# A change to a kernel

A Trainium2 kernel in Tile for eight cores. Each change is traced through the code before it is run; then its result is given, and at the end why.

## The inputs

From the reference program:

~~~python
kernel_name = 'mk_seq_preln_d2_jaxref_r4_9938b0'
~~~

The reference program's inputs, by name, type and shape, before any split over the cores:

~~~text
L0_attn_x: bfloat16 [4, 1024, 256]
L0_attn_W_qkv: bfloat16 [256, 768]
L0_attn_W_out: bfloat16 [256, 256]
L0_ffn_gate_w: bfloat16 [256, 8]
L0_ffn_gate_b: bfloat16 [8]
L0_ffn_rw1: bfloat16 [8, 256, 512]
L0_ffn_rb1: bfloat16 [8, 512]
L0_ffn_rw2: bfloat16 [8, 256, 512]
L0_ffn_rb2: bfloat16 [8, 512]
L0_ffn_rw3: bfloat16 [8, 512, 256]
L0_ffn_rb3: bfloat16 [8, 256]
L0_ffn_sw1: bfloat16 [2, 256, 512]
L0_ffn_sb1: bfloat16 [2, 512]
L0_ffn_sw2: bfloat16 [2, 256, 512]
L0_ffn_sb2: bfloat16 [2, 512]
L0_ffn_sw3: bfloat16 [2, 512, 256]
L0_ffn_sb3: bfloat16 [2, 256]
L1_attn_wq: bfloat16 [256, 256]
L1_attn_bq: bfloat16 [256]
L1_attn_wk: bfloat16 [256, 256]
L1_attn_bk: bfloat16 [256]
L1_attn_wv: bfloat16 [256, 256]
L1_attn_bv: bfloat16 [256]
L1_attn_wo: bfloat16 [256, 256]
L1_attn_bo: bfloat16 [256]
L1_attn_gamma: bfloat16 [256]
L1_attn_beta: bfloat16 [256]
L1_ffn_gate_w: bfloat16 [256, 8]
L1_ffn_experts: bfloat16 [8, 256, 256]
~~~

## The kernel

This version passes the check below. Parts that the changes do not touch are left out, as marked.

~~~python
import numpy as np
import ml_dtypes
import concourse.bass as bass
import concourse.tile as tile
from concourse import mybir
F32 = mybir.dt.float32
BF = mybir.dt.bfloat16
F16 = mybir.dt.float16
I32 = mybir.dt.int32
ALU = mybir.AluOpType
ACT = mybir.ActivationFunctionType
AX = mybir.AxisListType
P = 128
D = 256
NT = 4
RLMAX = 1e20
NB = 2
def input_shard_spec():
    return {}
def _tables():
    k = np.arange(64)[:, None]
    q = np.arange(128)[None, :]
    rel = q - k
    m = np.where((rel >= 0) & (rel <= 63), 0.0, -30000.0).astype(np.float32)
    m = np.concatenate([m, m], 0)
    mm = np.stack([m, m], 1)
    halo = np.stack([mm if c % 2 == 1 else np.stack([np.full_like(m, -30000.0), m], 1) for c in range(8)])
    m = mm
    sel = np.zeros((24, 8, 128), np.float32)
    for r in range(24):
        sel[r, r % 8, :] = 1.0
    iota8 = np.tile(np.arange(1, 9, dtype=np.float32)[None], (128, 1))
    c = np.arange(192)[None, :]
    p = np.arange(128)[:, None]
    sm = np.where((c > p) & (c <= p + 64), 0.0, -1e30).astype(np.float32)
    smh = np.stack([sm if r % 2 == 1 else np.where(c < 64, -1e30, sm) for r in range(8)]).astype(np.float32)
    return m, halo, sel, iota8, sm, smh
def kernel(tc, ins, outs):
    nc = tc.nc
    out = outs[0][:, :, :]
    ins = {k: v[tuple([slice(None)] * len(v.shape))] for k, v in ins.items()}
    bf = ml_dtypes.bfloat16
    m_np, halo_np, sel_np, iota_np, sm_np, smh_np = _tables()
    d_mask = nc.inline_tensor(m_np.reshape(128, 256).astype(bf), name="tbl_mask")
    d_halo = nc.inline_tensor(halo_np.reshape(8 * 128, 256).astype(bf), name="tbl_halo")
    d_sel = nc.inline_tensor(sel_np.reshape(24, 1024).astype(bf), name="tbl_sel")
    d_sm = nc.inline_tensor(sm_np.astype(bf), name="tbl_sm")
    d_smh = nc.inline_tensor(smh_np.reshape(8 * 128, 192).astype(bf), name="tbl_smh")
    d_iota = nc.inline_tensor(iota_np, name="tbl_iota")
    d_id16 = nc.inline_tensor(np.eye(128, dtype=np.float16), name="tbl_id16")
    d_idbf = nc.inline_tensor(np.eye(128, dtype=np.float32).astype(bf), name="tbl_idbf")
    pid = nc.partition_id()
    pinned = set()
    class InOrder:
        def __init__(self, name):
            self._name = name
        def __getattr__(self, op):
            call = getattr(getattr(nc, self._name), op)
            def issue(*args, **kw):
                r = call(*args, **kw)
                if self._name in pinned:
                    tc.keep_in_program_order(r)
                return r
            return issue
    te, ve, ae = InOrder("tensor"), InOrder("vector"), InOrder("scalar")
    xflat = ins["L0_attn_x"].rearrange("b s d -> (b s) d")
    with (
        tc.sbuf_pool(name="const", bufs=1) as cp,
        tc.sbuf_pool(name="act", bufs=1) as ap_,
        tc.sbuf_pool(name="work", bufs=3) as wp,
    ):
        cur = {}
        def ps_tile(tag, cols, name, dtype=F32):
            pool, spec = cur["p"]
            n, width = spec[tag]
            return pool.tile([P, width * (2 if dtype in (BF, F16) else 1)], dtype, tag=tag, bufs=n, name=name)
        def big(name="big", dtype=F32):
            return ps_tile("S", 0, name, dtype)
        def fp(name="f", dtype=F32, cols=512):
            return ps_tile("F" if "F" in cur["p"][1] else "H", cols, name, dtype)
        def yp(name="y", dtype=F32, cols=512):
            return ps_tile("y", cols, name, dtype) if "y" in cur["p"][1] else fp(name, dtype)
        def ctxp(name="ctx", dtype=F32, cols=512):
            return ps_tile("ctx" if "ctx" in cur["p"][1] else "S", cols, name, dtype)
        def hp(name):
            return ps_tile("H", 0, name) if "H" in cur["p"][1] else big(name)
        LAY0 = {"S": (3, 1024), "F": (1, 512), "y": (1, 512)}
        LAY1 = {"S": (2, 1024), "ctx": (1, 512), "H": (3, 512)}
        LAY3 = {"S": (2, 1536), "F": (1, 512), "ctx": (1, 512)}
        LAY2 = {"S": (2, 1024), "F": (2, 512), "y": (1, 512), "c": (1, 512)}
        x0 = ap_.tile([P, NT, D], BF, name="x0")
        xh = ap_.tile([64, D], BF, name="xh")
        wqkv = cp.tile([P, 2, 768], BF, name="wqkv")
        id16 = cp.tile([P, P], F16, name="id16")
        idbf = cp.tile([P, P], BF, name="idbf")
        mask = cp.tile([P, 2, P], BF, name="mask")
        hmask = cp.tile([P, 2, P], BF, name="hmask")
        wout = cp.tile([P, 2, D], BF, name="wout")
        nc.scalar.dma_start(out=wqkv[:], in_=ins["L0_attn_W_qkv"].rearrange("(k p) n -> p k n", p=P))
        nc.sync.dma_start(out=x0[:], in_=xflat[bass.ds(pid * 512, 512), :].rearrange("(t p) d -> p t d", p=P))
        nc.sync.dma_start(out=xh[:], in_=xflat[bass.ds((pid // 2) * 1024 + 448, 64), :])
# ... lines 102 to 106 left out
        gw0 = cp.tile([P, 2, 8], BF, name="gw0")
        nc.sync.dma_start(out=gw0[:], in_=ins["L0_ffn_gate_w"].rearrange("(k p) n -> p k n", p=P))
        gb0 = cp.tile([P, 8], BF, name="gb0")
        nc.sync.dma_start(out=gb0[:], in_=ins["L0_ffn_gate_b"].unsqueeze(0).broadcast_to([P, 8]))
        brow = cp.tile([80, P], BF, name="brow")
# ... lines 112 to 116 left out
        for e in range(10):
            w12 = cp.tile([P, 2, 2, 512], BF, tag=f"w12_{e}", name=f"w12_{e}")
            W1.append(w12[:, 0])
            W2.append(w12[:, 1])
            W3.append(cp.tile([P, 4, D], BF, name=f"w3_{e}"))
        order = [8, 9] + list(range(8))
        b3 = cp.tile([10, D], BF, name="b3")
        for n_, e in enumerate(order):
            s, i = ("s", e - 8) if e >= 8 else ("r", e)
            nc.sync.dma_start(out=W1[e], in_=ins[f"L0_ffn_{s}w1"][i].rearrange("(k p) n -> p k n", p=P))
# ... lines 127 to 132 left out
        for n in ("wq", "wk", "wv", "wo"):
            wl1[n] = cp.tile([P, 2, D], BF, name=f"l1{n}")
            nc.sync.dma_start(out=wl1[n][:], in_=ins[f"L1_attn_{n}"].rearrange("(k p) n -> p k n", p=P))
        def bcast_row(name, key):
            t = cp.tile([P, D], BF, name=name)
            nc.sync.dma_start(out=t[:], in_=ins[key].unsqueeze(0).broadcast_to([P, D]))
            return t
# ... lines 140 to 142 left out
        bvt = cp.tile([P, P], BF, name="bvt")
# ... lines 144 to 147 left out
        gw1 = cp.tile([P, 2, 8], BF, name="gw1")
        nc.sync.dma_start(out=gw1[:], in_=ins["L1_ffn_gate_w"].rearrange("(k p) n -> p k n", p=P))
        wex = cp.tile([P, 2, 8, D], BF, name="wex")
        for k in range(2):
            nc.sync.dma_start(out=wex[:, k], in_=ins["L1_ffn_experts"][:, k * 128:(k + 1) * 128, :].rearrange("e p n -> p e n"))
        sel = cp.tile([24, 8, P], BF, name="sel")
        nc.sync.dma_start(out=sel[:], in_=d_sel[:, :].rearrange("a (b c) -> a b c", b=8))
        iota8 = cp.tile([P, 8], F32, name="iota8")
        nc.sync.dma_start(out=iota8[:], in_=d_iota[:, :])
        mhalf = cp.tile([P, 1], F32, name="mhalf")
        nc.gpsimd.memset(mhalf[:], -0.5)
        ebase = cp.tile([P, 1, 1], F32, name="ebase")
        nc.gpsimd.memset(ebase[:], float(np.e))
        onesb = cp.tile([P, 1], BF, name="onesb")
        nc.gpsimd.memset(onesb[:], 1.0)
        def issue_after(inst, ref):
            tc.add_manual_dep(inst.ins, ref.ins.name,
                              mybir.DependencyInfo(mybir.DependencyClass.NoSync, mybir.DependencyReason.DATA), reason="issue order")
        def ln_stats(src, n=P, after=None):
            st = wp.tile([P, 6], F32, tag="bnst", name="bnst")
            i_ = ve.bn_stats(out=st[:n], in_=src)
            if after is not None:
                issue_after(i_, after)
            mv = wp.tile([P, 2], F32, tag="mv", bufs=6, name="mv")
            ve.bn_aggr(out=mv[:n], in_=st[:n])
            rs2 = wp.tile([P, 1], F32, tag="rs2", bufs=6, name="rs2")
            ve.tensor_scalar(out=mv[:n, 1:2], in0=mv[:n, 1:2], scalar1=1e-5, scalar2=None, op0=ALU.add)
            nc.gpsimd.tensor_tensor(out=rs2[:n], in0=mv[:n, 1:2], in1=mhalf[:n], op=ALU.pow)
            return mv, rs2
        def ln(dst, src, n=P):
            mv, rs = ln_stats(src, n)
            ve.tensor_scalar(out=dst, in0=src, scalar1=mv[:n, 0:1], scalar2=rs[:n, 0:1],
                                    op0=ALU.subtract, op1=ALU.mult)
        def transp2(dst, src, n=P, eng=None, tile_=None):
            ps = (tile_ or fp)("tp", F16, 1024)
            for k in range(2):
                te.transpose(out=ps[:, k * 128:k * 128 + n], in_=src[:, k * 128:(k + 1) * 128], identity=id16[:n, :n])
            v = ps[:, 0:256].rearrange("p (k t) -> p k t", k=2)[:, :, 0:n]
            (eng or ve.tensor_copy)(out=dst, in_=v)
        wqp = cp.tile([P, 2, 2, 16, 32], BF, name="wqp")
        ve.memset(wqp[:].rearrange("p a b c d -> p (a b c d)").bitcast(mybir.dt.uint32), 0)
        QT = ap_.tile([P, 4, 640], F16, name="QT")
        KT = ap_.tile([P, 4, 576], F16, name="KT")
        ve.memset(QT[:, :, 0:64], 0.0)
        ve.memset(QT[:, :, 576:640], 0.0)
        Vb = ap_.tile([P, 9, 8, 34], F16, name="Vb")
# ... lines 194 to 196 left out
        x1 = ap_.tile([P, NT, D], F32, name="x1")
        def pad_wq():
            for k in range(2):
                for j in range(2):
                    ve.tensor_copy(
                        out=wqp[:, j, k, :, 0:16],
                        in_=wqkv[:, k, j * 256:(j + 1) * 256].rearrange("p (h d) -> p h d", d=16))
        rla = ap_.tile([P, 2, 64], F32, name="rla")
# ... lines 205 to 207 left out
        wgt = ap_.tile([P, NT, 10], F32, name="wgt")
        w16 = ap_.tile([P, NT, 10], F16, name="w16")
        nc.gpsimd.memset(wgt[:, :, 8:10], 0.5)
        nc.gpsimd.memset(w16[:, :, 8:10], 0.5)
        wT = ap_.tile([10, 512], F16, name="wT")
        zT = ap_.tile([P, 2, 576], F16, name="zT")
        z2T = ap_.tile([P, 2, 512], F16, name="z2T")
        oT = ap_.tile([P, 2, 512], F16, name="oT")
        bias = cp.tile([P, 80], F32, name="bias")
        def b1col(e, m):
            i = e * 4 + m if e < 8 else 64 + (e - 8) * 4 + m
            return bias[:, i:i + 1]
        biash = cp.tile([P, 80], F32, name="biash")
        def b1h(e, m):
            i = e * 4 + m if e < 8 else 64 + (e - 8) * 4 + m
            return biash[:, i:i + 1]
        def b2col(e, m):
            i = 32 + e * 4 + m if e < 8 else 72 + (e - 8) * 4 + m
            return bias[:, i:i + 1]
        def l0_proj(pad):
# ... lines 228 to 231 left out
            for (a, n, t), (mv, rs) in zip(srcs, st):
                z = wp.tile([P, D], F16, tag="z", name="z")
# ... lines 234 to 265 left out
        PT = {}
        def l0_scores(kp):
            nkb = 2 if kp < 4 else 1
            for ab in range(2):
# ... lines 270 to 272 left out
                for g2 in range(2):
                    te.matmul(psv[:, g2, 0:nkb], lhsT=idbf[:], rhs=mk[:, 0:nkb].unsqueeze(2).broadcast_to([P, nkb, 2, P]),
                                     start=True, stop=False, skip_group_check=True)
                for b in range(nkb):
                    kb = kp * 2 + b
                    for hh in range(4):
                        for g2 in range(2):
                            g = ab * 2 + g2
                            j = hh % 2
                            te.matmul(
                                psv[64 * j:64 * j + 64, g2, b, hh // 2, :],
                                lhsT=KT[32 * g:32 * g + 32, hh, kb * 64:kb * 64 + 64],
                                rhs=QT[32 * g:32 * g + 32, hh, kb * 64:kb * 64 + 128],
                                start=False, stop=True, skip_group_check=True)
                pt = wp.tile([P, 2, 2, 2, P], BF, tag="pt", bufs=6, name="pt")
                if nkb == 2:
# ... lines 289 to 306 left out
        def l0_pv_safe(t, cv):
            sm = wp.tile([P, 2, 192], F32, tag="sm", bufs=1, name="smask")
            smk = wp.tile([P, 192], BF, tag="smk", bufs=1, name="smk")
# ... lines 310 to 313 left out
            for hp in range(2):
                for g in range(4):
                    ps = fp("ss")[:, 0:384].rearrange("p (j c) -> p j c", j=2)
                    for j in range(2):
                        hh = 2 * hp + j
                        te.matmul(ps[:, j, :], lhsT=QT[32 * g:32 * g + 32, hh, 64 + t * 128:192 + t * 128],
                                         rhs=KT[32 * g:32 * g + 32, hh, t * 128:t * 128 + 192], start=True, stop=True)
                    ve.tensor_tensor(out=sm[:], in0=ps, in1=smk[:].unsqueeze(1).broadcast_to([P, 2, 192]), op=ALU.add)
                    mx_ = wp.tile([P, 2], F32, tag="smx", bufs=2, name="smx")
                    ve.reduce_max(out=mx_[:], in_=sm[:], axis=AX.X)
                    ve.tensor_scalar(out=mx_[:], in0=mx_[:], scalar1=-0.25, scalar2=None, op0=ALU.mult)
                    pq = wp.tile([P, 2, 192], BF, tag="pt", bufs=6, name="pq")
# ... lines 326 to 332 left out
                    pT = wp.tile([P, 3, P], BF, tag="pt", bufs=6, name="pT")
# ... lines 334 to 337 left out
        def l0_out(t, safe=False):
# ... lines 339 to 344 left out
            o = wp.tile([P, D], F16, tag="o", name="o")
# ... lines 346 to 357 left out
            z = wp.tile([P, D], F16, tag="z", name="z")
# ... lines 359 to 363 left out
        def ffn_gate():
            lg = wp.tile([P, NT, 8], F32, tag="lg", bufs=1, name="lg")
            top = wp.tile([P, NT, 8], F32, tag="top", bufs=1, name="top")
# ... lines 367 to 375 left out
            dl = wp.tile([P, NT, 8], F32, tag="dl", bufs=1, name="dl")
            ve.tensor_tensor(out=dl[:], in0=lg[:], in1=top[:, :, 0:1].broadcast_to([P, NT, 8]), op=ALU.subtract)
            state["gexp"] = ae.activation(out=dl[:], in_=dl[:], func=ACT.Exp)
            yield
            ssum = wp.tile([P, NT], F32, tag="ssum", bufs=1, name="ssum")
# ... lines 381 to 385 left out
            ve.tensor_copy(out=w16[:, :, 0:8], in_=wgt[:, :, 0:8])
            ve.tensor_scalar(out=wgt[:, 2:4, NB:8], in0=wgt[:, 2:4, NB:8], scalar1=0.5, scalar2=None, op0=ALU.mult)
            ps = yp("wT", F16, 1024)
            for t in range(NT):
# ... lines 390 to 392 left out
            for hf in range(2):
                ps = (yp if hf else fp)("b3")
                for t in range(2):
                    tt = hf * 2 + t
                    te.matmul(ps[:, t * 256:(t + 1) * 256], lhsT=wT[:, tt * 128:(tt + 1) * 128], rhs=b3[:], start=True, stop=True)
                xv = x1[:, 2 * hf:2 * hf + 2, :].rearrange("p t d -> p (t d)")
                ve.tensor_tensor(out=xv, in0=xv, in1=ps[:], op=ALU.add)
            yield
        def ffn_down(e, hs, n, t0):
            ps = (yp if t0 else fp)("y")
            for t in range(n):
                for m in range(4):
                    te.matmul(ps[:, t * 256:(t + 1) * 256], lhsT=hs[m][:, t0 * 128 + t * 128:t0 * 128 + (t + 1) * 128],
                                     rhs=W3[e][:, m, :], start=(m == 0), stop=(m == 3))
            return ps
        def ffn_add(e, ps, n, tt0):
            for t in range(n):
                tt = tt0 + t
                ve.scalar_tensor_tensor(out=x1[:, tt, :], in0=ps[:, t * 256:(t + 1) * 256],
                                               scalar=wgt[:, tt, e:e + 1], in1=x1[:, tt, :], op0=ALU.mult, op1=ALU.add)
        def ffn_part(experts, c0, w, silu=True, gate=None, mid=None):
            prev = None
            n = w // 256
            late = []
            def finish(e, m, ps, s, h):
                if not silu:
                    th = s
                    ve.tensor_scalar(out=th[:], in0=th[:], scalar1=1.0, scalar2=None, op0=ALU.add)
                    s = wp.tile([P, w], F32, tag="silu", bufs=3, name="s")
                    ve.scalar_tensor_tensor(out=s[:], in0=ps[:, 0:w], scalar=b1col(e, m), in1=th[:],
                                                   op0=ALU.add, op1=ALU.mult)
                ve.scalar_tensor_tensor(out=h[:], in0=ps[:, w:2 * w], scalar=b2col(e, m), in1=s[:],
                                               op0=ALU.add, op1=ALU.mult)
            for e in experts:
                hs = []
                for m in range(4):
                    ps = big("h") if w == 512 or (silu and m % 2) else hp("h")
                    for j, W in enumerate((W1[e], W2[e])):
                        for k in range(2):
                            te.matmul(ps[:, j * w:(j + 1) * w], lhsT=W[:, k, m * 128:(m + 1) * 128],
                                             rhs=z2T[:, k, c0:c0 + w], start=(k == 0), stop=(k == 1))
                    down = prev is not None and m in ((1, 2) if silu else (2, 3))
                    if down:
                        t0 = n * (m - (1 if silu else 2))
                        yps = ffn_down(*prev, n, t0) if not silu else None
                    if not silu:
                        yield
                    h = wp.tile([P, w], BF, tag="glu", bufs=8, name="h")
                    hs.append(h)
                    if silu:
                        s = wp.tile([P, w], BF, tag="silu", bufs=3, name="s")
                        i_ = ae.activation(out=s[:], in_=ps[:, 0:w], func=ACT.Silu, bias=b1col(e, m))
                        if gate is not None and prev is None and m == 0:
                            issue_after(i_, state["gexp"])
                        finish(e, m, ps, s, h)
                        if down:
                            yps = ffn_down(*prev, n, t0)
                    else:
                        s = wp.tile([P, w], F32, tag="tanh", bufs=3, name="th")
                        ae.activation(out=s[:], in_=ps[:, 0:w], func=ACT.Tanh, bias=b1h(e, m), scale=0.5)
                        late.append((e, m, ps, s, h))
                        if len(late) > 1:
                            finish(*late.pop(0))
                    if down:
                        ffn_add(prev[0], yps, n, c0 // 128 + t0)
                    if gate is not None and m == 3:
                        next(gate, None)
                    if not (e == experts[-1] and m == 3):
                        yield
                prev = (e, hs)
            for x in late:
                finish(*x)
            for i in range(2):
                ffn_add(prev[0], ffn_down(*prev, n, n * i), n, c0 // 128 + n * i)
                if mid is not None:
                    mid(c0 // 128 + i)
            yield
        bqk = cp.tile([P, 2, 16], BF, name="bqk")
        w1p = cp.tile([P, 2, 2, 16, 32], BF, name="w1p")
        xnb = ap_.tile([P, NT, D], F32, name="xnb")
        z3T = ap_.tile([P, 2, 512], F16, name="z3T")
        c1T = ap_.tile([P, 2, 512], F16, name="c1T")
        z4T = ap_.tile([P, 2, 512], F16, name="z4T")
        x3 = x1
        QL = [ap_.tile([P, 8, 2, 64], F16, name=f"Q1_{i}") for i in range(2)]
        KL = [ap_.tile([P, 8, 2, 64], F16, name=f"K1_{i}") for i in range(2)]
        VL = [ap_.tile([P, 4, 8, 17], F16, name=f"V1_{i}") for i in range(2)]
        CN = {}
        zs = {}
        state = {}
        Y = [ap_.tile([P, 8, D], F16, name=f"Y{t}") for t in range(2)]
        def l1_qk(hf, ih, j):
            dst = (QL if j == 0 else KL)[hf]
            ps = big("qk1") if state.get("first") else fp("qk1")
            for c2 in range(2):
                for i in range(4):
                    for k in range(2):
                        for g in range(4):
                            te.matmul(
                                ps[32 * g:32 * g + 32, (i * 2 + c2) * 64:(i * 2 + c2 + 1) * 64],
                                lhsT=w1p[:, j, k, c2 * 8 + ih * 4 + i, :],
                                rhs=z3T[:, k, hf * 256 + g * 64:hf * 256 + (g + 1) * 64],
                                start=(k == 0), stop=(k == 1), tile_position=(0, 32 * g))
                if c2 == 0:
                    yield
            state["ev"] = ve.tensor_tensor(
                out=dst[:, ih * 4:ih * 4 + 4],
                in0=ps[:, 0:512].rearrange("p (i c t) -> p i c t", i=4, c=2),
                in1=bqk[:, j].rearrange("p (c i) -> p i c", c=2)[:, ih * 4:ih * 4 + 4].unsqueeze(3).broadcast_to([P, 4, 2, 64]),
                op=ALU.add)
            yield
        def l1_v(hf):
            ps = fp("v1")
            for hq in range(4):
                h = hf * 4 + hq
                for c2 in range(2):
                    for k in range(2):
                        te.matmul(ps[64 * c2:64 * c2 + 64, hq * 128:(hq + 1) * 128],
                                         lhsT=z3T[:, k, h * 64:(h + 1) * 64], rhs=wl1["wv"][:, k, c2 * 128:(c2 + 1) * 128],
                                         start=(k == 0), stop=(k == 1))
            for hq in range(4):
                ve.tensor_tensor(
                    out=VL[hf][:, hq, :, 0:16],
                    in0=ps[:, hq * 128:(hq + 1) * 128].rearrange("p (i d) -> p i d", i=8),
                    in1=bvt[:].rearrange("p (i d) -> p i d", i=8), op=ALU.add)
            yield
        def l1_ln(t):
            mv, rs = ln_stats(x1[:, t, :])
            z = wp.tile([P, D], F16, tag="z", name="z")
            ve.tensor_scalar(out=z[:], in0=x1[:, t, :], scalar1=mv[:, 0:1], scalar2=rs[:, 0:1],
                                    op0=ALU.subtract, op1=ALU.mult)
            zs[t] = (z, mv, rs)
        def l1_pre(hf, wait=0):
            for _ in range(wait):
                yield
            for t in (2 * hf, 2 * hf + 1):
                transp2(z3T[:, :, t * 128:(t + 1) * 128], zs[t][0], tile_=(lambda *a: big(a[0], F16)) if state.get("first") else None,
                        eng=ae.copy if state.get("first") else None)
                yield
            yield from l1_qk(hf, 0, 0)
            yield from l1_qk(hf, 0, 1)
            state["s", hf] = True
            yield
            for t in (2 * hf, 2 * hf + 1):
                _, mv, rs = zs[t]
                i_ = ve.tensor_scalar(out=xnb[:, t, :], in0=x1[:, t, :], scalar1=mv[:, 0:1], scalar2=rs[:, 0:1],
                                             op0=ALU.subtract, op1=ALU.mult)
                issue_after(i_, state["ev"])
                nc.gpsimd.tensor_tensor(out=xnb[:, t, :], in0=xnb[:, t, :], in1=bo[:], op=ALU.add)
                nc.gpsimd.tensor_tensor(out=x1[:, t, :], in0=x1[:, t, :], in1=beta[:], op=ALU.add)
            yield from l1_v(hf)
            yield from l1_qk(hf, 1, 1)
            state["k", hf] = True
            yield from l1_qk(hf, 1, 0)
            state["q", hf] = True
        def l1_norm(hf, qh, g0, g1, cv):
            rl = rl1.rearrange("p (h t) (a i) -> p h (t a) i", h=2, a=2)[:, hf, g0:g1, qh * 4:qh * 4 + 4]
            ve.reciprocal(out=rl, in_=cv[:, g0:g1, :, 16])
            ve.tensor_tensor(out=CN[hf][:, g0:g1, qh * 4:qh * 4 + 4, :], in0=cv[:, g0:g1, :, 0:16],
                                    in1=rl.unsqueeze(3).broadcast_to([P, g1 - g0, 4, 16]), op=ALU.mult)
        def new_cn(hf):
            CN[hf] = wp.tile([P, 4, 8, 16], F16, tag="cn", bufs=2, name="cn")
        def l1_attn(hf, bg, main=None, rate=1.0):
            units = [(qh, kt, g) for qh in range(2) for kt in range(8) for g in range(4)]
            nu = 4 if main else 3
            groups = [units[i:i + nu] for i in range(0, len(units), nu)]
            ctx = {}
            acc = 0
            new_cn(hf)
            def need(key):
                while key not in state:
                    step(bg)
            def pv(grp, pt):
                for n, (qh, kt, g) in enumerate(grp):
                    first = qh not in ctx
                    if first:
                        ctx[qh] = ctxp("ctx1")[:, 0:272].rearrange("p (g i c) -> p g i c", g=4, i=4)
                    cv = ctx[qh]
                    for i in range(4):
                        te.matmul(cv[:, g, i, :], lhsT=pt[n][:, i * 128:(i + 1) * 128],
                                         rhs=VL[hf][:, g, kt, :],
                                         start=(first and i == 0), stop=(kt == 7),
                                         skip_group_check=True)
                    if kt == 7 and g == 3:
                        l1_norm(hf, qh, 0, 4, cv)
            pend = []
            for grp in groups:
                qh, kt, g = grp[-1]
                need(("s", hf))
                if kt >= 4:
                    need(("k", hf))
                if qh:
                    need(("q", hf))
                nt = 2 if nu == 4 else 3
                sp = [big("s1") for _ in range(0, len(grp), nt)]
                for n, (qh, kt, g) in enumerate(grp):
                    state["after"] = te.matmul(
                        sp[n // nt][:, n % nt * 512:(n % nt + 1) * 512],
                        lhsT=KL[hf][32 * g:32 * g + 32, kt].rearrange("p c t -> p (c t)"),
                        rhs=QL[hf][32 * g:32 * g + 32, qh * 4:qh * 4 + 4].rearrange("p i c t -> p (i c t)"),
                        start=True, stop=True)
                pts = []
                for n in range(0, len(grp), nt):
                    w = min(nt, len(grp) - n)
                    pt = wp.tile([P, 3, 512], BF, tag="pt", bufs=6, name="p1")
                    ae.activation(out=pt[:, 0:w].rearrange("p n q -> p (n q)"), in_=sp[n // nt][:, 0:w * 512], func=ACT.Exp, scale=0.25)
                    pts += [pt[:, i] for i in range(w)]
                pend.append((grp, pts))
                acc += rate
                while main and acc >= 1:
                    acc -= 1
                    step(main)
                    step(main)
                    if not main:
                        bg.append(l1_pre(1, 2))
                if len(pend) > (1 if nu == 4 else 2):
                    pv(*pend.pop(0))
                step(bg)
                if nu == 4:
                    step(bg)
            while main:
                step(main)
                if not main:
                    bg.append(l1_pre(1, 1))
            for x in pend:
                pv(*x)
        def l1_y(t, n=4, eng=ae.copy):
            for q in range(8 // n):
                ps = big("y1") if n == 4 else fp("y1")
                for e2 in range(n // 2):
                    for k in range(2):
                        i_ = te.matmul(ps[:, e2 * 512:(e2 + 1) * 512], lhsT=z4T[:, k, t * 128:(t + 1) * 128],
                                              rhs=wex[:, k, q * n + e2 * 2:q * n + e2 * 2 + 2, :].rearrange("p e n -> p (e n)"),
                                              start=(k == 0), stop=(k == 1))
                        if "after" in state:
                            issue_after(i_, state["after"])
                eng(out=Y[t][:, q * n:q * n + n, :].rearrange("p e n -> p (e n)"), in_=ps[:, 0:n * 256])
                yield
        def l1_attn_safe():
            for hf in range(2):
                new_cn(hf)
                Q1, K1, V1 = QL[hf], KL[hf], VL[hf]
                for qh in range(2):
                    cv = ctxp("ctxs")[:, 0:272].rearrange("p (g i c) -> p g i c", g=4, i=4)
                    for g, i4 in [(g, i4) for g in range(4) for i4 in range(4)]:
                        i = qh * 4 + i4
                        sp = big("ss1")
                        for n in range(2):
                            te.matmul(
                                sp[:, n * 512:(n + 1) * 512],
                                lhsT=Q1[32 * g:32 * g + 32, i].rearrange("p c t -> p (c t)"),
                                rhs=K1[32 * g:32 * g + 32, n * 4:n * 4 + 4].rearrange("p i c t -> p (i c t)"),
                                start=True, stop=True)
                        mx_ = wp.tile([P, 1], F32, tag="smx", bufs=2, name="smx1")
                        ve.reduce_max(out=mx_[:], in_=sp[:, 0:1024], axis=AX.X)
                        ve.tensor_scalar(out=mx_[:], in0=mx_[:], scalar1=-0.25, scalar2=None, op0=ALU.mult)
                        pq = wp.tile([P, 1024], BF, tag="pt", bufs=6, name="pq1")
                        ae.activation(out=pq[:], in_=sp[:, 0:1024], func=ACT.Exp, bias=mx_[:, 0:1], scale=0.25)
                        pst = fp("st1", BF)
                        for kt in range(8):
                            te.transpose(out=pst[:, kt * 128:(kt + 1) * 128], in_=pq[:, kt * 128:(kt + 1) * 128], identity=idbf[:])
                        pT = wp.tile([P, 1024], BF, tag="pt", bufs=6, name="pT1")
                        ve.tensor_copy(out=pT[:], in_=pst[:, 0:1024])
                        for kt in range(8):
                            te.matmul(cv[:, g, i4, :], lhsT=pT[:, kt * 128:(kt + 1) * 128], rhs=V1[:, g, kt, :],
                                             start=(kt == 0), stop=(kt == 7))
                    l1_norm(hf, qh, 0, 4, cv)
                for t in (2 * hf, 2 * hf + 1):
                    for _ in l1_post(t):
                        pass
            for t in range(2):
                for _ in l1_y(t):
                    pass
        def l1_post(t, eng=None):
            cn = CN[t // 2]
            yield
            ps = fp("ct", F16, 1024)
            for a in range(2):
                te.transpose(out=ps[:, a * 128:(a + 1) * 128], in_=cn[:, 2 * (t % 2) + a].rearrange("p i d -> p (i d)"), identity=id16[:])
            (eng or ve.tensor_copy)(
                out=c1T[:, :, t * 128:(t + 1) * 128].rearrange("p c (a t) -> p a c t", a=2),
                in_=ps[:, 0:256].rearrange("p (a c t) -> p a c t", a=2, c=2))
            yield
            ps2 = fp("ao1")
            for k in range(2):
                te.matmul(ps2[:, 0:D], lhsT=c1T[:, k, t * 128:(t + 1) * 128], rhs=wl1["wo"][:, k, :],
                                 start=(k == 0), stop=(k == 1))
            o1 = wp.tile([P, D], F32, tag="o1", name="o1")
            ve.tensor_tensor(out=o1[:], in0=ps2[:, 0:D], in1=xnb[:, t, :], op=ALU.add)
            mv, rs = ln_stats(o1[:])
            ve.scalar_tensor_tensor(out=o1[:], in0=o1[:], scalar=mv[:, 0:1], in1=gamma[:], op0=ALU.subtract, op1=ALU.mult)
            ve.scalar_tensor_tensor(out=x3[:, t, :], in0=o1[:], scalar=rs[:, 0:1], in1=x3[:, t, :], op0=ALU.mult, op1=ALU.add)
            yield
            z = wp.tile([P, D], F16, tag="z", name="z")
            ln(z[:], x3[:, t, :])
            yield
            yield
            yield
            transp2(z4T[:, :, t * 128:(t + 1) * 128], z, eng=eng)
            yield
        def step(q):
            while q:
                try:
                    next(q[0])
                    return
                except StopIteration:
                    q.pop(0)
        def both(a, b):
            while True:
                n = next(a, 1), next(b, 1)
                if n == (1, 1):
                    return
                yield
        okt = ap_.tile([P, 2, 64], F32, name="okt")
        okc = ap_.tile([P, 1], F32, name="okc")
        ones1 = ap_.tile([P, 1], F32, name="ones1")
        nc.gpsimd.memset(ones1[:], 1.0)
        oki = ap_.tile([1, 1], I32, name="oki")
        osum = ap_.tile([1, 1], F32, name="osum")
        kown = ap_.tile([P, 33], F32, name="kown")
        nc.gpsimd.memset(kown[:, 32:33], 0.0)
        def flag_check():
            ve.tensor_scalar(out=okt[:], in0=rla[:], scalar1=1e-30, scalar2=None, op0=ALU.is_ge)
            ve.scalar_tensor_tensor(out=okt[:], in0=rla[:], scalar=RLMAX, in1=okt[:], op0=ALU.is_le, op1=ALU.mult,
                                           accum_out=okc[:])
            fps = fp("okps")
            te.matmul(fps[0:1, 0:1], lhsT=ones1[:], rhs=okc[:], start=True, stop=True)
            ve.tensor_scalar(out=kown[0:1, 32:33], in0=fps[0:1, 0:1], scalar1=16384.0, scalar2=None, op0=ALU.is_equal)
        def run_main():
            with tc.psum_pool(name="psA", bufs=1) as pp:
                cur["p"] = (pp, LAY1)
                l0_proj(True)
                l0_scores(0)
                l0_scores(1)
                bps = yp("bps", BF, 1024)
                te.transpose(out=bps[:, 0:80], in_=brow[:], identity=idbf[:80, :80])
                ve.tensor_copy(out=bias[:], in_=bps[:, 0:80])
                ve.tensor_scalar(out=biash[:], in0=bps[:, 0:80], scalar1=0.5, scalar2=None, op0=ALU.mult)
                gens = []
                for t in range(NT):
                    for g in gens:
                        next(g, None)
                    gens.append(l0_out(t))
                    next(gens[-1])
                    if t < 3:
                        l0_scores(t + 2)
                for _ in range(5):
                    for g in gens:
                        next(g, None)
                gate = ffn_gate()
                next(gate)
                nc.gpsimd.memset(bqk[:], 0.0)
                for j, n in enumerate(("bq", "bk")):
                    for g in range(4):
                        nc.sync.dma_start(
                            out=bqk[32 * g:32 * g + 16, j, :],
                            in_=ins[f"L1_attn_{n}"].rearrange("(c d) -> d c", d=16))
                nc.gpsimd.memset(w1p[:], 0.0)
                for j, n in enumerate(("wq", "wk")):
                    for k in range(2):
                        nc.gpsimd.tensor_copy(
                            out=w1p[:, j, k, :, 0:16],
                            in_=wl1[n][:, k, :].rearrange("p (h d) -> p h d", d=16))
                for hf in range(2):
                    nc.gpsimd.memset(VL[hf][:, :, :, 16:17], 1.0)
                for _ in ffn_part(order[:2 + NB], 0, 512, gate=gate):
                    pass
                for _ in ffn_part(order[2 + NB:], 0, 256, mid=l1_ln):
                    pass
                fb = ffn_part(order[2 + NB:], 256, 256, silu=False, mid=l1_ln)
                for _ in range(3):
                    next(fb)
                pinned.update(("tensor", "scalar"))
                state["first"] = True
                g0 = l1_pre(0)
                while ("s", 0) not in state:
                    next(g0)
                    next(fb)
                state.pop("first")
                bg = [g0]
                l1_attn(0, bg, [fb], 1.5)
                while ("s", 1) not in state:
                    step(bg)
            with tc.psum_pool(name="psB2", bufs=1) as pp:
                cur["p"] = (pp, LAY3)
                bg.extend([both(l1_post(0), l1_post(1)), l1_y(0, 2, ve.tensor_copy)])
                l1_attn(1, bg)
                pinned.clear()
                while bg:
                    step(bg)
                state.pop("after", None)
                last = [[l1_post(2, ae.copy)], [l1_post(3, ae.copy)]]
                for n in range(3):
                    for q in last:
                        step(q)
                    if n == 0:
                        flag_check()
                last.append([l1_y(1)])
                while any(last):
                    for q in last:
                        step(q)
        def run_safe():
            state.pop("after", None)
            ve.memset(kown[0:1, 32:33], 1.0)
            for e in range(9):
                w12 = cp.tile([P, 2, 2, 512], BF, tag=f"w12_{e}", name=f"w12b_{e}")
                W1[e], W2[e] = w12[:, 0], w12[:, 1]
                s, i = ("s", e - 8) if e >= 8 else ("r", e)
                nc.sync.dma_start(out=W1[e], in_=ins[f"L0_ffn_{s}w1"][i].rearrange("(k p) n -> p k n", p=P))
                nc.sync.dma_start(out=W2[e], in_=ins[f"L0_ffn_{s}w2"][i].rearrange("(k p) n -> p k n", p=P))
            with tc.psum_pool(name="psC", bufs=1) as pp:
                cur["p"] = (pp, LAY0)
                l0_proj(False)
                for t in range(NT):
                    for _ in l0_out(t, True):
                        pass
                gate = ffn_gate()
                next(gate)
                for g in (ffn_part(order[:2 + NB], 0, 512, gate=gate), ffn_part(order[2 + NB:], 0, 256),
                          ffn_part(order[2 + NB:], 256, 256, silu=False)):
                    for _ in g:
                        pass
                for hf in range(2):
                    for t in range(2):
                        l1_ln(2 * hf + t)
                    for _ in l1_pre(hf):
                        pass
                l1_attn_safe()
        memo = {}
        def at(shape, dt, name):
            if name not in memo:
                memo[name] = ap_.tile(shape, dt, name=name)
            return memo[name]
        def tail():
            with tc.psum_pool(name="psD", bufs=1) as pp:
                cur["p"] = (pp, LAY2)
                tail_body()
        def tail_body():
            ps = yp("gate1")
            for t in range(NT):
                for k in range(2):
                    te.matmul(ps[:, t * 8:t * 8 + 8], lhsT=z4T[:, k, t * 128:(t + 1) * 128], rhs=gw1[:, k, :],
                                     start=(k == 0), stop=(k == 1))
            ve.tensor_scalar(out=kown[:, 0:32], in0=ps[:, 0:32], scalar1=1e-6, scalar2=None, op0=ALU.max)
            every = at([P, 8, 33], F32, "every")
            with tc.collective(replica_groups=[list(range(8))], shared_outs=[every[:]], sems=1) as cc:
                (recv,) = cc.sems
                cc.remote_dma_broadcast_einops(every[:], kown[:], remote_sem=recv, repeat="R p f -> S p R f")
                cc.wait_inc(recv, 16, acquire=[every[:]])
            for t in (2, 3):
                Y[t:] = []
                Y.append(cp.tile([P, 8, D], F16, tag=f"w12_{t + 5}", name=f"Y{t}"))
            ybg = [l1_y(2, 2), l1_y(3, 2)]
            ka = at([P, 8, 8], F32, "ka")
            ve.tensor_copy(out=ka[:].rearrange("p (h t) e -> p h (t e)", h=2),
                                  in_=every[:, bass.ds((pid // 2) * 2, 2), 0:32])
            kb_ = at([P, 8, 8], BF, "kbf")
            ve.tensor_copy(out=kb_[:], in_=ka[:])
            r = at([P, 8], F32, "rsc")
            rb = at([P, 8], BF, "rbf")
            nc.gpsimd.memset(rb[:], 1.0)
            kc = at([P, 8, 8], F32, "kc")
            for it in range(8):
                ps = yp("cs")
                for s in range(8):
                    state["after"] = te.matmul(ps[:, 0:8], lhsT=rb[:, s:s + 1].broadcast_to([P, P]), rhs=kb_[:, s, :], start=(s == 0), stop=(s == 7))
                step(ybg)
                c = wp.tile([P, 8], F32, tag="cs", name="cs")
                ve.reciprocal(out=c[:], in_=ps[:, 0:8])
                ve.tensor_tensor(out=kc[:], in0=ka[:], in1=c[:].unsqueeze(1).broadcast_to([P, 8, 8]), op=ALU.mult)
                rsum = wp.tile([P, 8], F32, tag="rsum", name="rsum")
                ve.reduce_sum(out=rsum[:], in_=kc[:], axis=AX.X)
                with nc.allow_low_precision(reason="bf16 matmul operand"):
                    ve.reciprocal(out=(r if it == 7 else rb)[:], in_=rsum[:])
            while ybg:
                step(ybg)
            sc = at([P, 8, 8], F32, "sc")
# ... lines 870 to 888 left out
            ownt = [cp.tile([P, 2, 512], F32, tag=f"w12_{i + 4}", name=f"own{i}") for i in range(3)]
            own = [ownt[e // 2][:, e % 2, :] for e in range(6)]
            for e in range(5):
                ps = fp("ob")
                te.matmul(ps[:, 0:512], lhsT=sel[:, e, :], rhs=sTo[:], start=True, stop=True)
                ae.copy(out=own[e], in_=ps[:, 0:512])
                if e == 1:
                    ae.copy(out=sT[:], in_=pst[0:24, 0:1024])
            cnt = ps_tile("c", 0, "cnt")[:, 0:20].rearrange("p (e t) -> p e t", e=5)
            first = True
            for e in range(5):
                for j in range(8):
                    cm = wp.tile([P, 512], BF, tag="cmp", bufs=4, name="cm")
                    ve.tensor_scalar(out=cm[:], in0=own[e], scalar1=sc[:, j, e:e + 1], scalar2=None, op0=ALU.is_lt)
                    for t in range(NT):
                        te.matmul(cnt[:, e, t:t + 1], lhsT=cm[:, t * 128:(t + 1) * 128], rhs=onesb[:],
                                         start=first, stop=(j == 7), skip_group_check=True)
                        first = False
            for e in (5, 6, 7):
                ps = big("bc")
                for hf in range(2):
                    te.matmul(ps[:, hf * 512:(hf + 1) * 512], lhsT=sel[:, e, :], rhs=sT[:, hf * 512:(hf + 1) * 512], start=True, stop=True)
                for t in range(NT):
                    jk = wp.tile([P, 1024], BF, tag="pt", bufs=6, name="jka")
# ... lines 913 to 928 left out
            allo = [cp.tile([P, 8, D], BF, tag=f"w12_{t}", name=f"allo{t}") for t in range(NT)]
            of = out.rearrange("b s d -> (b s) d").rearrange("(r t p) d -> p t r d", r=8, t=NT)
            with tc.collective(replica_groups=[list(range(8))], shared_outs=[a[:] for a in allo], sems=NT) as cc:
                recv = cc.sems
                for t in range(NT):
                    ps = fp("fin")
                    for e in range(8):
                        dg = wp.tile([P, P], F16, tag="dg", bufs=16, name="dg")
# ... lines 937 to 954 left out
~~~

## The check

Each version is built for the chip and then run in the instruction-level simulator with its race detector on. The run must end, and the outputs must be finite and agree with the reference within bounds. A version can fail by a data race, a semaphore race, a deadlock, NaN or inf, wrong values, a read of memory that it has not written, or a refusal by the build. The simulator fills memory that was never written with NaN and refuses most reads of bytes that still belong to an earlier tile. Tile gives a tile its slot at its first write; tiles of one tag take their slots in the order in which the code first writes them, while other ready work may be reordered; a deadlock over slots is found when the kernel is built.

## Change 1, to the kernel above

~~~diff
--- before.py
+++ after.py
@@ -14,7 +14,7 @@
 D = 256
 NT = 4
 RLMAX = 1e20
-NB = 2
+NB = 3
 def input_shard_spec():
     return {}
 def _tables():
@@ -510,6 +510,8 @@
                         te.matmul(ps[64 * c2:64 * c2 + 64, hq * 128:(hq + 1) * 128],
                                          lhsT=z3T[:, k, h * 64:(h + 1) * 64], rhs=wl1["wv"][:, k, c2 * 128:(c2 + 1) * 128],
                                          start=(k == 0), stop=(k == 1))
+                if hq == 1:
+                    yield
             for hq in range(4):
                 ve.tensor_tensor(
                     out=VL[hf][:, hq, :, 0:16],
@@ -552,12 +554,11 @@
                                     in1=rl.unsqueeze(3).broadcast_to([P, g1 - g0, 4, 16]), op=ALU.mult)
         def new_cn(hf):
             CN[hf] = wp.tile([P, 4, 8, 16], F16, tag="cn", bufs=2, name="cn")
-        def l1_attn(hf, bg, main=None, rate=1.0):
+        def l1_attn(hf, bg, main=None, rate=()):
             units = [(qh, kt, g) for qh in range(2) for kt in range(8) for g in range(4)]
             nu = 4 if main else 3
             groups = [units[i:i + nu] for i in range(0, len(units), nu)]
             ctx = {}
-            acc = 0
             new_cn(hf)
             def need(key):
                 while key not in state:
@@ -576,7 +577,7 @@
                     if kt == 7 and g == 3:
                         l1_norm(hf, qh, 0, 4, cv)
             pend = []
-            for grp in groups:
+            for n_grp, grp in enumerate(groups):
                 qh, kt, g = grp[-1]
                 need(("s", hf))
                 if kt >= 4:
@@ -598,22 +599,20 @@
                     ae.activation(out=pt[:, 0:w].rearrange("p n q -> p (n q)"), in_=sp[n // nt][:, 0:w * 512], func=ACT.Exp, scale=0.25)
                     pts += [pt[:, i] for i in range(w)]
                 pend.append((grp, pts))
-                acc += rate
-                while main and acc >= 1:
-                    acc -= 1
+                for _ in range(rate[n_grp % len(rate)] if main else 0):
                     step(main)
                     step(main)
                     if not main:
-                        bg.append(l1_pre(1, 2))
+                        bg.append(l1_pre(1, 3))
                 if len(pend) > (1 if nu == 4 else 2):
                     pv(*pend.pop(0))
                 step(bg)
-                if nu == 4:
+                if nu == 4 and not main:
                     step(bg)
             while main:
                 step(main)
                 if not main:
-                    bg.append(l1_pre(1, 1))
+                    bg.append(l1_pre(1, 0))
             for x in pend:
                 pv(*x)
         def l1_y(t, n=4, eng=ae.copy):
@@ -760,17 +759,20 @@
                 for _ in ffn_part(order[2 + NB:], 0, 256, mid=l1_ln):
                     pass
                 fb = ffn_part(order[2 + NB:], 256, 256, silu=False, mid=l1_ln)
-                for _ in range(3):
+                for _ in range(5):
                     next(fb)
                 pinned.update(("tensor", "scalar"))
                 state["first"] = True
                 g0 = l1_pre(0)
+                n = 0
                 while ("s", 0) not in state:
                     next(g0)
-                    next(fb)
+                    if n in (1, 4, 5):
+                        next(fb)
+                    n += 1
                 state.pop("first")
                 bg = [g0]
-                l1_attn(0, bg, [fb], 1.5)
+                l1_attn(0, bg, [fb], (1, 1, 1, 2, 1, 2, 1, 2, 1, 2, 2, 1, 2, 1, 2, 1))
                 while ("s", 1) not in state:
                     step(bg)
             with tc.psum_pool(name="psB2", bufs=1) as pp:
~~~

### Trace

1. The diff, hunk by hunk.
 - `NB = 2` becomes 3. It touches `wgt[:, 2:4, NB:8]` and the splits `order[:2 + NB]` and `order[2 + NB:]`.
 - `l1_v` gains `if hq == 1: yield` inside its first `hq` loop. It touches one PSUM tile (`fp("v1")`, tag H in LAY1) and the trip on which `VL[hf]` is written.
 - `l1_attn`: `rate` becomes a tuple, `acc` goes, and groups are enumerated. The while loop over `acc` becomes a for loop over `rate[n_grp % len(rate)]`.
 - `l1_pre(1, 2)` becomes `l1_pre(1, 3)`. In the trailing loop `l1_pre(1, 1)` becomes `l1_pre(1, 0)`.
 - The second `step(bg)` of a group now needs `nu == 4 and not main`.
 - `run_main`: five `next(fb)` at first instead of three, then `next(fb)` only at n = 1, 4 and 5. The rate is a 16-entry tuple.

2. NB = 3. `order` is [8, 9, 0..7]. The first `ffn_part` takes 8, 9, 0, 1, 2, and the other two take 3..7. The tanh form in `finish` computes (x + b)(1 + tanh), which is twice silu. The halving in `wgt[:, 2:4, NB:8]` therefore has to cover experts 3..7 for token tiles 2 and 3. `fb` runs at c0 = 256, which is tiles 2 and 3. The slice 3:8 covers exactly those experts, so weights and forms agree. `w16`, copied before the halving, is used for the `b3` term, which has no factor of two.

3. How many yields does `fb` have now? Five experts with four `m` give 20 mid yields, 19 end yields (the last is suppressed), and one at the end: 40. Five are used at first. Then the `while ("s", 0)` loop runs on `g0`:
 - n = 0 and 1: the two `transp2` yields.
 - n = 2 and 3: `l1_qk(0, 0, 0)`.
 - n = 4 and 5: `l1_qk(0, 0, 1)`.
 - n = 6: sets `state["s", 0]` and stops at the bare `yield`.
 `fb` moves at n = 1, 4 and 5, so 8 are used and 32 remain.

4. Can the new for loop append `l1_pre(1, 3)` twice? Its range is fixed before `main` empties, so a rate of 2 whose first trip empties `main` would append twice. The 33rd step meets StopIteration and pops; that is the first step of pair 17. Cumulative pairs by group are 1, 2, 3, 5, 6, 8, 9, 11, 12, 14, 16, 17. Pair 17 falls in group 11, whose rate is 1. One append results. The tuple has 16 entries and there are 64 / 4 = 16 groups, so the index is in range. For hf = 1, `rate` is `()`, but `main` is None and the conditional picks 0 without evaluating the modulo.

5. Does `l1_pre(1, 3)` start after its inputs exist? `zs[2]` and `zs[3]` come from `mid=l1_ln` in `fb`'s last executed section, before its 40th yield. That is step 32, before the append at step 33. This holds.

6. When is `VL[0]` written, relative to its first reader? On entry to `l1_attn(0, ...)`, `g0` stands at the yield just after `state["s", 0] = True`. `need(("s", 0))` takes no step, and kt = 0 and qh = 0 ask for nothing else.
 - Group 0: scores and exps are issued, and `pend` has length 1. One pair goes to `main`, which stays non-empty. `len(pend) > 1` is false. `step(bg)` resumes `g0`: it writes `xnb` and `x1`, then enters `l1_v(0)`, issues the matmuls of hq = 0 and hq = 1, and stops at the new `yield`. The line `if nu == 4 and not main:` is false, so there is no second step.
 - Group 1: scores and exps are issued, and `pend` has length 2. One pair goes to `main`. Now `len(pend) > 1` holds and `pv(*pend.pop(0))` runs, before this group's `step(bg)`.
 - That `pv` covers group 0: qh = 0, kt = 0, g = 0..3. It issues `rhs=VL[hf][:, g, kt, :]`, that is, `VL[0][:, 0..3, 0, 0:17]`.

7. Who has written those bytes by then? The printed writers of `VL[0]` are `nc.gpsimd.memset(VL[hf][:, :, :, 16:17], 1.0)`, which fills only column 16, and the `ve.tensor_tensor` evacuations in `l1_v`, which fill columns 0:16. The evacuations stand after the whole first `hq` loop, so all four wait for the second `step(bg)`, at the end of group 1. Columns 0:16 are unwritten for every g when `pv` is issued.

8. Could dependency tracking rescue this? Dependencies follow the order in which accesses are traced. The read comes first, so the later evacuation becomes a write after a read and waits for the matmul; it cannot be hoisted before it. The tensor engine is also pinned to program order here. `VL[0]` is a bufs=1 tile of the `act` pool with its own name, so no earlier trip supplies values. Without the change, group 0 took two `bg` steps and `l1_v` needed only one, so the write preceded the read.

9. Does hf = 1 share the fault? There `nu` is 3 and `pv` waits for `len(pend) > 2`, which is first true in group 2. With `g1` at its "s" yield on entry, groups 0 and 1 give two `bg` steps, which finish `l1_v(1)`. That half is written before it is read.

10. The `need` loops for hf = 0. From the "s" yield, k is set on step 5 and q on step 7. Groups 0..3 give four steps, and `need(("k", 0))` in group 4 takes the fifth. The step at the end of group 4 is the sixth, and group 5 gives the seventh. Group 8 finds q set, so no spin on an empty `bg` occurs.

11. The v1 PSUM tile stays open across the yield. While it is open, `fb` takes an H tile through `hp`, out of three slots. A slot cycle here would need the evacuation to wait on work behind it. The only printed addition of that kind is that the evacuation waits for the premature matmuls, which themselves wait only on exps and the ctx tile. No cycle is visible.

12. Parts of `l0_*`, `ffn_gate` and `tail_body` are left out, and the finding does not depend on them. The fault in steps 6 and 7 is certain on every schedule: the first `pv` of half 0 multiplies by 16 of 17 columns that hold no written data. The simulator holds NaN there, so NaN would follow into `ctx` and `CN[0]`. The first event is the read of never-written SBUF. The forecast is that the version fails at that read, with reported NaN the nearest alternative label.

Verdict before the run: it reads memory that it has not written, or goes out of bounds (chance of passing: 4 in 100).

### Result

The version read memory that it had not written, or went out of bounds.

~~~text
concourse.bass_interp.WorkerFailure: Worker process crashed during simulation: 1 (exit code 1), 2 (exit code 1), 3 (exit code 1), 4 (exit code 1), 5 (exit code 1), 6 (exit code 1), 7 (exit code 1), 8 (exit code 1)
Worker 1 raised RuntimeError: Attempt to read data for sbuf tensor V1_0_252 (id: 77) accessed memory that's partially uninitialized
(The other workers' errors are in this exception's `raised`, and on stderr.)
~~~

## Trying a fix

Steps 6 and 7 found this fault. The tensor `V1_0_252` in the message is `VL[0]`, read by group 0's `pv` during group 1. "Partially uninitialized" fits: only column 16 is filled, while columns 0:16 await the evacuations behind the `yield` added in `l1_v`.

~~~diff
--- before.py
+++ after.py
@@ -518,4 +518,5 @@
                     in0=ps[:, hq * 128:(hq + 1) * 128].rearrange("p (i d) -> p i d", i=8),
                     in1=bvt[:].rearrange("p (i d) -> p i d", i=8), op=ALU.add)
+            state["v", hf] = True
             yield
         def l1_ln(t):
@@ -565,4 +566,5 @@
                     step(bg)
             def pv(grp, pt):
+                need(("v", hf))
                 for n, (qh, kt, g) in enumerate(grp):
                     first = qh not in ctx
~~~

The first `pv` of half 0 now takes one `bg` step, which traces all four evacuations before the read; half 1 needs no extra step. `k` and `q` arrive in groups 3 and 5. The risk is the three H slots: in group 2 the open `qk1` tile meets two `h` tiles and a `y` tile. The older `h` tile can be released by `finish` without that `y` tile, so no cycle is expected. A fault hidden in later code remains possible. Chance of passing: 85 in 100.

The patched version passed the check.

The run confirms that all columns are written before `pv` reads them and that no slot deadlock or race arises; the patched version was not run on a chip. The patch cures the fault. Group 1 of half 0 now takes two `bg` steps, so part of the spacing that the change set up there is given up, while the new `yield` stays. The two hunks were tested only together. Other places to mend, such as dropping the `yield` or calling `pv` after the group's `step(bg)`, were not tried.

## Why change 1 failed

Tile orders accesses as the code traces them, so a generator's write protects a read only if its step is taken first. Before the change a step count alone gave this: `l1_v` needed one step, and group 0 took two. No key stood behind it.

By the code's issue order a chip would be harmed too (not run): those matmuls would multiply whatever SBUF held, and the later evacuation would be ordered behind the read.

The trace in hindsight. The forecast was right. Steps 6 and 7 decided it and hold. The counts in steps 3, 4 and 10 hold for the failing version; in the patched version k arrives one group earlier, in group 3, and q still arrives in group 5.

Step 11 is false in "which themselves wait only on exps and the ctx tile": the matmuls also read column 16, written by the gpsimd `memset`, and the pinned tensor engine keeps them behind earlier tensor work. The v1 matmuls of hq 2 and 3 also come after them. The failing version reached simulation, so the build found no slot deadlock.

Step 2 rests partly on left-out lines for how `w16` reaches `wT`.

To carry over. When a `yield` is added inside a generator that produces a tile, or the number of steps given to it per trip is cut, recount the steps up to the tile's first read. Check that the new count still puts the write before that read, as it does for half 1 here, or guard the read with a key that is set after the write.
